# A change to a kernel

A Trainium2 kernel in Tile for eight cores. Each change is traced through the code before it is run; then its result is given, and at the end why.

## The inputs

From the reference program:

~~~python
kernel_name = 'mk_xattn_ffn_d1_seqx_r4_cf50e4'
~~~

The reference program's inputs, by name, type and shape, before any split over the cores:

~~~text
x: bfloat16 [2, 1024, 256]
ctx_1024: bfloat16 [2, 77, 256]
mask_1xSxS2_ff0: bfloat16 [1, 1024, 77]
L0_xattn_kernel_q: bfloat16 [256, 256]
L0_xattn_bias_q: bfloat16 [256]
L0_xattn_kernel_k: bfloat16 [256, 256]
L0_xattn_bias_k: bfloat16 [256]
L0_xattn_kernel_v: bfloat16 [256, 256]
L0_xattn_bias_v: bfloat16 [256]
L0_ffn_gate_w: bfloat16 [256, 32]
L0_ffn_shared_gate_w: bfloat16 [256, 512]
L0_ffn_shared_up_w: bfloat16 [256, 512]
L0_ffn_shared_down_w: bfloat16 [512, 256]
L0_ffn_routed_gate_w: bfloat16 [32, 256, 512]
L0_ffn_routed_up_w: bfloat16 [32, 256, 512]
L0_ffn_routed_down_w: bfloat16 [32, 512, 256]
~~~

## The kernel

This version passes the check below.

~~~python
import contextlib
import concourse.bass as bass
import concourse.tile as tile
from concourse import mybir
BF = mybir.dt.bfloat16
F16 = mybir.dt.float16
F32 = mybir.dt.float32
MD = mybir.dt.float32r
I32 = mybir.dt.int32
U32 = mybir.dt.uint32
ALU = mybir.AluOpType
ACT = mybir.ActivationFunctionType
AX = mybir.AxisListType
DRAM = bass.MemoryType.DRAM
PSUM = bass.MemoryType.PSUM
EIGHT = ("core_a", "core_b", "hbm")
FOUR = ("core_b", "hbm")
GROUP = [list(range(8))]
NR = 5
NX = NR + 3
M64 = 1.5 * 2.0 ** 29
M128 = 1.5 * 2.0 ** 30
NKEY = 77
NK = 78
def input_shard_spec():
    return {
        "x": ("core_a", FOUR, None),
        "ctx_1024": ("core_a", None, None),
        "mask_1xSxS2_ff0": (None, FOUR, None),
    }
def kernel(tc, ins, outs):
    nc = tc.nc
    V, S, G, PE, SP = nc.vector, nc.scalar, nc.gpsimd, nc.tensor, nc.sync
    out = outs[0]
    pidv = nc.vector.partition_id()
    with (
        tc.tile_pool(name="cst", bufs=1) as cst,
        tc.tile_pool(name="wk", bufs=1) as wk,
        tc.tile_pool(name="rot", bufs=2) as rot,
        tc.tile_pool(name="dram", bufs=1, space=DRAM) as dp,
        tc.tile_pool(name="ps", bufs=2, space=PSUM) as ps,
        tc.manual_schedule(),
    ):
        def load(eng, shape, src, name, pool=cst):
            t = pool.tile(shape, BF, name=name)
            eng.dma_start(out=t[:], in_=src)
            return t
        wq = load(SP, [128, 2, 256], ins["L0_xattn_kernel_q"][:].rearrange("(k p) d -> p k d", p=128), "wq")
        ctx = load(SP, [NKEY, 256], ins["ctx_1024"][0], "ctx")
        wkk = load(SP, [128, 2, 256], ins["L0_xattn_kernel_k"][:].rearrange("(k p) d -> p k d", p=128), "wkk")
        x = load(SP, [128, 2, 256], ins["x"][0].rearrange("(t p) f -> p t f", p=128), "x")
        wv = load(SP, [128, 2, 256], ins["L0_xattn_kernel_v"][:].rearrange("(k p) d -> p k d", p=128), "wv")
        bvr = load(SP, [1, 256], ins["L0_xattn_bias_v"][:].unsqueeze(0), "bvr")
        mask = load(SP, [128, 2, NKEY], ins["mask_1xSxS2_ff0"][0].rearrange("(t p) f -> p t f", p=128), "mask")
        gw = load(SP, [128, 2, 32], ins["L0_ffn_gate_w"][:].rearrange("(k p) e -> p k e", p=128), "gw")
        sg = load(SP, [128, 2, 512], ins["L0_ffn_shared_gate_w"][:].rearrange("(k p) i -> p k i", p=128), "sg")
        su = load(SP, [128, 2, 512], ins["L0_ffn_shared_up_w"][:].rearrange("(k p) i -> p k i", p=128), "su")
        sd = load(SP, [128, 4, 256], ins["L0_ffn_shared_down_w"][:].rearrange("(k p) i -> p k i", p=128), "sd")
        rg = cst.tile([128, NR, 2, 512], BF, name="rg")
        ru = cst.tile([128, NR, 2, 512], BF, name="ru")
        rd = cst.tile([128, NR, 4, 256], BF, name="rd")
        pids = nc.sync.partition_id()
        def routed_load(r, names="gud", expert=None):
            e = pids * 4 + r if expert is None else expert
            for n in names:
                dst, src, k = {"g": (rg, "L0_ffn_routed_gate_w", 2), "u": (ru, "L0_ffn_routed_up_w", 2),
                               "d": (rd, "L0_ffn_routed_down_w", 4)}[n]
                SP.dma_start(out=dst[:, r], in_=ins[src][bass.ds(e, 1)].rearrange("o (k p) i -> p (o k) i", p=128))
        routed_load(0)
        routed_load(1)
        tinyo = wk.tile([128, 2], F32, name="tinyo")
        tiny = wk.tile([128, 2], F32, name="tiny")
        V.memset(tiny[:], 0.0)
        S.activation(tinyo[:], tiny[:], ACT.Exp)
        onesb = cst.tile([128, 128], BF, name="onesb")
        V.memset(onesb[:], 1.0)
        V.tensor_copy(tiny[:, 0:1], onesb[:, bass.ds(pidv, 1)])
        ident = cst.tile([128, 128], BF, name="ident")
        G.affine_select(out=ident[:], in_=onesb[:], compare_op=ALU.is_equal, fill=0.0, base=0,
                        pattern=[[-1, 128]], channel_multiplier=1)
        bkc = load(G, [128, 2], ins["L0_xattn_bias_k"][:].rearrange("(k p) -> p k", p=128), "bkc")
        bq = load(G, [128, 2], ins["L0_xattn_bias_q"][:].rearrange("(k p) -> p k", p=128), "bq")
        bvc = load(G, [128, 2], ins["L0_xattn_bias_v"][:].rearrange("(k p) -> p k", p=128), "bvc")
        negc = cst.tile([128, 2], BF, name="negc")
        V.memset(negc[:], -1.0 / 256.0)
        mhalf = cst.tile([128, 2], F32, name="mhalf")
        V.memset(mhalf[:], -0.5)
        ctxT = wk.tile([128, 2, NK], BF, name="ctxT")
        V.memset(ctxT[:, :, NKEY:NK], 0.0)
        p = wk.tile([128, 2, NK], MD, name="p")
        V.memset(p[:].bitcast(F32)[:, :, NKEY:NK], 0.0)
        identf = cst.tile([128, 128], MD, name="identf")
        V.tensor_copy(identf[:], ident[:])
        PARTS = ((0, 6), (6, 12), (12, 16))
        A1x = [wk.tile([128, 128, b - a], BF, name=f"A1x{a}") for a, b in PARTS]
        for A, (a, b) in zip(A1x[:2], PARTS):
            S.activation(A[:, 64:128], onesb[:, 0:64].unsqueeze(2).to_broadcast([128, 64, b - a]), ACT.Copy, scale=0.0)
        V.memset(A1x[2][:, 64:128], 0.0)
        ipi = cst.tile([128, 128], I32, name="ipi")
        G.iota(ipi[:], pattern=[[1, 128]], base=0, channel_multiplier=0)
        zerob = cst.tile([128, 128], BF, name="zerob")
        G.memset(zerob[:], 0.0)
        ntri = cst.tile([128, 128], BF, name="ntri")
        G.affine_select(out=ntri[:], in_=zerob[:], compare_op=ALU.is_gt, fill=-1.0, base=0,
                        pattern=[[1, 128]], channel_multiplier=-1)
        none = cst.tile([128, 128], BF, name="none")
        G.memset(none[:], -1.0)
        bkf = wk.tile([128, 2], F32, name="bkf")
        G.tensor_scalar(bkf[:], bkc[:], 1.0 / 16.0, None, op0=ALU.mult)
        tki = cst.tile([128, 16], I32, name="tki")
        G.iota(tki[:], pattern=[[128, 8], [1024, 2]], base=0, channel_multiplier=1)
        x8i = cst.tile([128, 8], I32, name="x8i")
        G.iota(x8i[:], pattern=[[32, 4], [8, 2]], base=0, channel_multiplier=0)
        m8 = cst.tile([128, 32, 8], F32, name="m8")
        iof = cst.tile([128, 32], F32, name="iof")
        tkf = cst.tile([128, 16], F32, name="tkf")
        iop = cst.tile([128, 128, 8], BF, name="iop")
        t1i = cst.tile([128, 8, 4], I32, name="t1i")
        id4 = wk.tile([128, 4], F32, name="id4")
        xall = dp.tile([2048, 256], BF, name="xall")
        mall = wk.tile([128, 8, 36], F16, name="mall")
        sall = wk.tile([128, 8, 2], F32, name="sall")
        dall = dp.tile([4 * 1024 + 4 * 512, 256], BF, name="dall")
        fall = [wk.tile([128, 8, 256], BF, name=f"fall{t}") for t in range(2)]
        cc = tc.collective(replica_groups=GROUP, sems=6 + NX, shared_outs=[
            xall[:], mall[:], sall[:], dall[:], fall[0][:], fall[1][:]]).__enter__()
        sems = list(cc.sems)
        def bcast(dst, src, pattern, acquire):
            sem = sems.pop()
            inc = cc.remote_dma_broadcast_einops(dst, src, remote_sem=sem, repeat=pattern)
            cc.wait_inc(sem, inc, acquire=[acquire])
        def small(shape, dtype=F32, name="sm", tag="sm"):
            return ps.tile(shape, dtype, name=name, tag=tag)
        def fill(dst, n):
            for _ in range(n):
                PE.matmul(dst, lhsT=onesb[:, :dst.shape[0]], rhs=onesb[:, :dst.shape[-1]], start=True, stop=True)
        wps = small([128, 128], F32, "wps", tag="d")
        fill(wps[:], 18)
        wmp = small([128, 2], F32, "wmp", tag="g")
        for j in range(2):
            for k in range(2):
                PE.matmul(wmp[:, j:j + 1], lhsT=wq[:, k, j * 128:(j + 1) * 128], rhs=negc[:, 0:1],
                          start=k == 0, stop=k == 1)
        ctp = small([128, 2, 80], BF, "ctp")
        for k in range(2):
            PE.transpose(ctp[:, k, :NKEY], ctx[:, k * 128:(k + 1) * 128], ident[:NKEY, :NKEY])
        wqps = [small([128, 256], BF, "wqp", tag="ud"[j]) for j in range(2)]
        for j in range(2):
            for k in range(2):
                PE.transpose(wqps[j][:, k * 128:(k + 1) * 128], wq[:, k, j * 128:(j + 1) * 128], ident[:])
        wmn = wk.tile([128, 2], F32, name="wmn")
        wqT = wk.tile([128, 2, 256], MD, name="wqT")
        V.tensor_copy(wmn[:], wmp[:])
        S.copy(ctxT[:, :, :NKEY], ctp[:, :, :NKEY])
        S.activation(wqT[:, 0, :], wqps[0][:], ACT.Identity, bias=wmn[:, 0:1])
        V.tensor_scalar(wqT[:, 1, :], wqps[1][:], wmn[:, 1:2], None, op0=ALU.add)
        kpps = [small([128, NK], F32, "kpp", tag="gu"[j]) for j in range(2)]
        fill(kpps[0][:], 1)
        for j in range(2):
            for k in range(2):
                PE.matmul(kpps[j][:], lhsT=wkk[:, k, j * 128:(j + 1) * 128], rhs=ctxT[:, k, :],
                          start=k == 0, stop=k == 1)
        xp = small([128, 2, 256], BF, "xp")
        Ap = small([128, 2, NK], F32, "Ap", tag="d")
        fill(Ap[:].rearrange("p a b -> p (a b)")[:, 0:128], 3)
        for k in range(2):
            for t in range(2):
                PE.transpose(xp[:, k, t * 128:(t + 1) * 128], x[:, t, k * 128:(k + 1) * 128], ident[:])
        fill(Ap[:].rearrange("p a b -> p (a b)")[:, 0:128], 1)
        st1 = wk.tile([128, 2, 6], F32, name="st1")
        mv1 = wk.tile([128, 2, 2], F32, name="mv1")
        xT = wk.tile([128, 2, 256], BF, name="xT")
        kpT = [wk.tile([128, NK], MD, name=f"kpT{j}") for j in range(2)]
        S.activation(kpT[0][:], kpps[0][:], ACT.Identity, bias=bkf[:, 0:1], scale=1.0 / 16.0)
        V.tensor_scalar(kpT[1][:], kpps[1][:], 1.0 / 16.0, bkf[:, 1:2], op0=ALU.mult, op1=ALU.add)
        V.bn_stats(st1[:, 0, :], x[:, 0, :])
        V.bn_stats(st1[:, 1, :], x[:, 1, :])
        S.copy(xT[:], xp[:])
        for t in range(2):
            V.bn_aggr(mv1[:, t, :], st1[:, t, :])
        ve1 = wk.tile([128, 2], F32, name="ve1")
        V.tensor_scalar(ve1[:], mv1[:, :, 1], 1e-5, None, op0=ALU.add)
        bqb = wk.tile([128, 2, 128], MD, name="bqb")
        G.tensor_copy(bqb[:], bq[:].unsqueeze(2).to_broadcast([128, 2, 128]))
        bvf = wk.tile([128, 2], F32, name="bvf")
        G.tensor_copy(bvf[:], bvc[:])
        rstd1 = wk.tile([128, 2], F32, name="rstd1")
        G.tensor_tensor(rstd1[:], ve1[:], mhalf[:], op=ALU.pow)
        xc = wk.tile([128, 2, 256], F32, name="xc")
        for t in range(2):
            G.tensor_scalar(xc[:, t, :], x[:, t, :], mv1[:, t, 0:1], None, op0=ALU.subtract)
        G.tensor_scalar(iop[:], ipi[:].unsqueeze(2).to_broadcast([128, 128, 8]), -63.5, None, op0=ALU.add)
        G.memset(m8[:], 1.0)
        G.memset(m8[:, :, 0:1], 0.0)
        G.iota(t1i[:], pattern=[[128, 8], [1024, 4]], base=64, channel_multiplier=0)
        for k in range(2):
            for j in range(2):
                PE.matmul(Ap[:, k, :], lhsT=wqT[:, j, k * 128:(k + 1) * 128], rhs=kpT[j][:],
                          start=j == 0, stop=j == 1)
        gsp = small([128, 32], F32, "gsp", tag="d")
        for k in range(2):
            PE.matmul(gsp[:], lhsT=onesb[:], rhs=gw[:, k, :], start=k == 0, stop=k == 1)
        S.copy(iof[:], ipi[:, 0:32])
        S.copy(tkf[:], tki[:])
        gc = wk.tile([128, 2, 32], MD, name="gc")
        gch = wk.tile([128, 2, 2, 32], BF, name="gch")
        for k in range(2):
            V.scalar_tensor_tensor(gc[:, k, :], in0=gsp[:], scalar=-1.0 / 256.0, in1=gw[:, k, :],
                                   op0=ALU.mult, op1=ALU.add)
        ccp = small([128, NK], F32, "ccp", tag="g")
        for j in range(2):
            PE.matmul(ccp[:], lhsT=bqb[:, j, :], rhs=kpT[j][:], start=j == 0, stop=j == 1)
        Ah = wk.tile([128, 2, NK], BF, name="Ah")
        Al = wk.tile([128, 2, NK], BF, name="Al")
        S.copy(Ah[:], Ap[:])
        V.tensor_tensor(Al[:], Ap[:], Ah[:], op=ALU.subtract)
        cm = wk.tile([128, 2, NKEY], F32, name="cm")
        V.tensor_tensor(cm[:], mask[:], ccp[:, :NKEY].unsqueeze(1).to_broadcast([128, 2, NKEY]), op=ALU.add)
        vtp = small([128, 2, NK], F32, "vtp", tag="u")
        for j in range(2):
            for k in range(2):
                PE.matmul(vtp[:, j, :], lhsT=wv[:, k, j * 128:(j + 1) * 128], rhs=ctxT[:, k, :],
                          start=k == 0, stop=k == 1)
        vpT = wk.tile([128, 2, NK], MD, name="vpT")
        for j in range(2):
            S.activation(vpT[:, j, :], vtp[:, j, :], ACT.Identity, bias=bvf[:, j:j + 1])
        lgps = [small([128, NK], F32, "lgp") for t in range(2)]
        vpp = small([NK, 256], F32, "vpp", tag="g")
        fill(vpp[:, 0:128], 6)
        for t in range(2):
            for n, part in enumerate((Ah, Al)):
                for k in range(2):
                    PE.matmul(lgps[t][:], lhsT=xT[:, k, t * 128:(t + 1) * 128], rhs=part[:, k, :],
                              start=n == 0 and k == 0, stop=n == 1 and k == 1)
        for k in range(2):
            PE.matmul(vpp[:], lhsT=ctxT[:, k, :], rhs=wv[:, k, :], start=k == 0, stop=False)
        PE.matmul(vpp[:], lhsT=onesb[:1, :NK], rhs=bvr[:], start=False, stop=True)
        ptps = [small([NK, 128], F32, "ptp", tag="du"[t]) for t in range(2)]
        fill(ptps[0][:], 4)
        vgp = small([NK, 32], F32, "vgp", tag="g")
        for k in range(2):
            PE.matmul(vgp[:], lhsT=vpT[:, k, :], rhs=gc[:, k, :], start=k == 0, stop=k == 1)
        vgx = wk.tile([NK, 32], MD, name="vgx")
        psm = wk.tile([128, 2], F32, name="psm")
        lg = wk.tile([128, 2, NKEY], F32, name="lg")
        nmx = wk.tile([128, 2], F32, name="nmx")
        rsm = wk.tile([128, 2], F32, name="rsm")
        pT = wk.tile([NK, 2, 128], MD, name="pT")
        def logits(t):
            V.scalar_tensor_tensor(lg[:, t, :], in0=lgps[t][:, :NKEY], scalar=rstd1[:, t:t + 1], in1=cm[:, t, :],
                                   op0=ALU.mult, op1=ALU.add)
            if t == 0:
                V.tensor_copy(gch[:, 0], gc[:].bitcast(F32))
            else:
                V.tensor_tensor(gch[:, 1], gc[:].bitcast(F32), gch[:, 0], op=ALU.subtract)
            V.tensor_reduce(nmx[:, t:t + 1], lg[:, t, :], axis=AX.X, op=ALU.max, negate=True)
        def expo(t):
            S.activation(p[:, t, :NKEY], lg[:, t, :], ACT.Exp, bias=nmx[:, t:t + 1], scale=1.0,
                         accum_out=psm[:, t:t + 1])
        logits(0)
        logits(1)
        fill(ptps[0][:], 4)
        xgp = small([128, 2, 32], F32, "xgp", tag="sm")
        for t in range(2):
            for n in range(2):
                for k in range(2):
                    PE.matmul(xgp[:, t, :], lhsT=xT[:, k, t * 128:(t + 1) * 128], rhs=gch[:, n, k, :],
                              start=n == 0 and k == 0, stop=n == 1 and k == 1)
        xg = wk.tile([128, 2, 32], F32, name="xg")
        expo(0)
        S.copy(vgx[:], vgp[:])
        expo(1)
        S.copy(xg[:], xgp[:])
        vst = wk.tile([NK, 6], F32, name="vst")
        vmv = wk.tile([NK, 2], F32, name="vmv")
        vpx = wk.tile([NK, 258], MD, name="vpx")
        nvm = wk.tile([NK, 1], F32, name="nvm")
        V.bn_stats(vst[:], vpp[:])
        PE.matmul(ptps[0][:], lhsT=p[:, 0, :], rhs=identf[:], start=True, stop=True)
        PE.matmul(ptps[1][:], lhsT=p[:, 1, :], rhs=identf[:], start=True, stop=True)
        V.tensor_copy(pT[:, 0, :], ptps[0][:])
        V.reciprocal(rsm[:, 0:1], psm[:, 0:1])
        V.bn_aggr(vmv[:], vst[:])
        V.tensor_copy(pT[:, 1, :], ptps[1][:])
        V.tensor_scalar(nvm[:], vmv[:, 0:1], -1.0, None, op0=ALU.mult)
        V.reciprocal(rsm[:, 1:2], psm[:, 1:2])
        rtps = [small([128, 32], F32, "rtp", tag=("u", "sm")[t]) for t in range(2)]
        rl = wk.tile([128, 2, 32], F32, name="rl")
        mx8 = wk.tile([128, 2, 8], F32, name="mx8")
        ix8 = wk.tile([128, 2, 8], U32, name="ix8")
        def router(t):
            V.scalar_tensor_tensor(rl[:, t, :], in0=rtps[t][:], scalar=rsm[:, t:t + 1], in1=xg[:, t, :],
                                   op0=ALU.mult, op1=ALU.add)
        for t in range(2):
            PE.matmul(rtps[t][:], lhsT=pT[:, t, :], rhs=vgx[:], start=True, stop=True)
        router(0)
        S.activation(vpx[:, 0:256], vpp[:], ACT.Identity, bias=nvm[:, 0:1])
        V.tensor_copy(vpx[:, 256:258], vmv[:, 0:1].to_broadcast([NK, 2]))
        V.max(mx8[:, 0, :], rl[:, 0, :])
        router(1)
        V.max_index(ix8[:, 0, :], mx8[:, 0, :], rl[:, 0, :])
        V.max(mx8[:, 1, :], rl[:, 1, :])
        V.max_index(ix8[:, 1, :], mx8[:, 1, :], rl[:, 1, :])
        meta = wk.tile([128, 36], F16, name="meta")
        oh = wk.tile([128, 2, 32], BF, name="oh")
        V.tensor_tensor(oh[:], ix8[:, :, 0].unsqueeze(2).to_broadcast([128, 2, 32]),
                        iof[:].unsqueeze(1).to_broadcast([128, 2, 32]), op=ALU.is_equal)
        V.tensor_copy(meta[:, 0:2], ix8[:, :, 0])
        V.tensor_copy(id4[:], iof[:, bass.ds(pidv * 4, 4)])
        xb = cst.tile([128, 8], F32, name="xb")
        V.tensor_scalar(xb[:], x8i[:], id4[:, 0:1], 16.0, op0=ALU.add, op1=ALU.mult)
        ops_ = []
        fps3 = small([128, 128], F32, "fps3", tag="u")
        fill(fps3[:], 8)
        for t in range(2):
            op_ = small([128, 258], F32, "op_", tag="gd"[t])
            ops_.append(op_)
            PE.matmul(op_[:], lhsT=pT[:, t, :], rhs=vpx[:], start=True, stop=True)
        fill(fps3[:], 6)
        lrp = small([128, 3, 32], F32, "lrp", tag="u")
        PE.matmul(lrp[:, 0, :], lhsT=ntri[:], rhs=oh[:, 0, :], start=True, stop=False)
        PE.matmul(lrp[:, 0, :], lhsT=none[:], rhs=oh[:, 1, :], start=False, stop=True)
        PE.matmul(lrp[:, 1, :], lhsT=ntri[:], rhs=oh[:, 1, :], start=True, stop=True)
        PE.matmul(lrp[:, 2, :], lhsT=onesb[:], rhs=oh[:, 0, :], start=True, stop=False)
        PE.matmul(lrp[:, 2, :], lhsT=onesb[:], rhs=oh[:, 1, :], start=False, stop=True)
        fps = small([128, 128], F32, "fps")
        fill(fps[:], 56)
        x2 = wk.tile([128, 2, 256], F32, name="x2")
        x2b = wk.tile([128, 2, 256], BF, name="x2b")
        sq = wk.tile([128, 2, 256], BF, name="sq")
        vs2 = wk.tile([128, 2], F32, name="vs2")
        m2 = wk.tile([128, 2], F32, name="m2")
        def res2(t):
            V.scalar_tensor_tensor(x2[:, t, :], in0=ops_[t][:, 0:256], scalar=rsm[:, t:t + 1], in1=xc[:, t, :],
                                   op0=ALU.mult, op1=ALU.add)
            S.copy(x2b[:, t, :], x2[:, t, :])
        S.copy(meta[:, 4:36], lrp[:, 2, :])
        res2(0)
        lrj = wk.tile([128, 2, 32], F32, name="lrj")
        V.scalar_tensor_tensor(lrj[:], in0=lrp[:, 0:2, :], scalar=-63.5, in1=oh[:], op0=ALU.add, op1=ALU.mult)
        with nc.allow_low_precision(reason="one term is not zero, a multiple of 1/2 below 1024"):
            V.tensor_reduce(meta[:, 2:4], lrj[:], axis=AX.X, op=ALU.add)
        bcast(mall[:], meta[:], "R p f -> S p R f", mall[:])
        xv = xall[:].rearrange("(t c p) f -> t p c f", t=2, p=128)
        bcast(xv[0], x2b[:, 0:1, :], "R p a f -> S p (R a) f", xv[0])
        res2(1)
        bcast(xv[1], x2b[:, 1:2, :], "R p a f -> S p (R a) f", xv[1])
        G.memset(rg[0:1, 2, 0, 0:1], 0.0)
        routed_load(2, "g")
        for t in range(2):
            V.scalar_tensor_tensor(m2[:, t:t + 1], in0=ops_[t][:, 256:257], scalar=rsm[:, t:t + 1],
                                   in1=mv1[:, t, 0:1], op0=ALU.mult, op1=ALU.add)
        r5 = wk.tile([128, 8, 2, 5], F32, name="r5")
        S.activation(sq[:, 0, :], x2[:, 0, :], ACT.Square, accum_out=vs2[:, 0:1])
        S.copy(r5[:, :, :, 4], mall[:, :, 2:4])
        S.activation(sq[:, 1, :], x2[:, 1, :], ACT.Square, accum_out=vs2[:, 1:2])
        c32 = wk.tile([128, 32, 8], F32, name="c32")
        S.copy(c32[:], mall[:, :, 4:36].rearrange("p c e -> p e c"))
        ve2 = wk.tile([128, 2], F32, name="ve2")
        G.tensor_scalar(ve2[:], vs2[:], 1.0 / 256.0, 1e-5, op0=ALU.mult, op1=ALU.add)
        rstd2 = wk.tile([128, 2], F32, name="rstd2")
        G.tensor_tensor(rstd2[:], ve2[:], mhalf[:], op=ALU.pow)
        zz = wk.tile([128, 2], F32, name="zz")
        G.tensor_tensor(zz[:], mx8[:, :, 0], rstd2[:], op=ALU.mult)
        th = wk.tile([128, 2], F32, name="th")
        S.activation(th[:], zz[:], ACT.Tanh, scale=0.5)
        hb = [wk.tile([128, 256], BF, name=f"hb{t}") for t in range(2)]
        S.activation(hb[0][:], x2[:, 0, :], ACT.Copy, scale=rstd2[:, 0:1])
        sc = wk.tile([128, 2], F32, name="sc")
        G.tensor_scalar(sc[:], th[:], 1.0, 0.5, op0=ALU.add, op1=ALU.mult)
        G.tensor_tensor(sc[:], sc[:], rstd2[:], op=ALU.mult)
        G.memset(ru[0:1, 2, 0, 0:1], 0.0)
        routed_load(2, "u")
        bcast(sall[:], sc[:], "R p f -> S p R f", sall[:])
        G.memset(rg[0:1, 3, 0, 0:1], 0.0)
        routed_load(3, "g")
        S.activation(tinyo[:], hb[0][:, 0:2], ACT.Silu)
        cn4 = wk.tile([128, 4, 8], F32, name="cn4")
        oh4 = wk.tile([128, 8, 2, 4], F32, name="oh4")
        inc4 = wk.tile([128, 4, 8], F32, name="inc4")
        oh4f = oh4[:].rearrange("p c t e -> p (c t) e")
        w0 = wk.tile([128, 16, 4], F32, name="w0")
        rk = wk.tile([128, 16], F32, name="rk")
        b128 = wk.tile([128, 16], F32, name="b128")
        pos = wk.tile([128, 16], BF, name="pos")
        R0 = wk.tile([128, 16, 4], F16, name="R0")
        M = wk.tile([128, 16, 4], F32, name="M")
        Rs = wk.tile([128, 16, 4], F16, name="Rs")
        b4 = b128[:].unsqueeze(2).to_broadcast([128, 16, 4])
        V.tensor_copy(cn4[:], mall[:, :, bass.ds(pidv * 4 + 4, 4)].rearrange("p c e -> p e c"))
        V.tensor_tensor(oh4[:], mall[:, :, 0:2].unsqueeze(3).to_broadcast([128, 8, 2, 4]),
                        id4[:].unsqueeze(1).unsqueeze(1).to_broadcast([128, 8, 2, 4]), op=ALU.is_equal)
        V.tensor_tensor_scan(inc4[:].rearrange("p e c -> p (e c)"), m8[:, 0:4, :].rearrange("p e c -> p (e c)"),
                             cn4[:].rearrange("p e c -> p (e c)"), 0.0, op0=ALU.mult, op1=ALU.add)
        V.tensor_tensor(w0[:], oh4f, tkf[:].unsqueeze(2).to_broadcast([128, 16, 4]), op=ALU.mult)
        V.tensor_tensor(r5[:, :, :, 0:4], inc4[:].rearrange("p e c -> p c e").unsqueeze(2).to_broadcast([128, 8, 2, 4]),
                        oh4[:], op=ALU.mult)
        V.tensor_reduce(rk[:], r5[:].rearrange("p c t e -> p (c t) e"), axis=AX.X, op=ALU.add)
        V.tensor_scalar(b128[:], rk[:], M128, M128, op0=ALU.add, op1=ALU.subtract)
        V.tensor_tensor(pos[:], rk[:], b128[:], op=ALU.subtract)
        V.scalar_tensor_tensor(R0[:], in0=b4, scalar=0.0, in1=w0[:], op0=ALU.is_equal, op1=ALU.mult)
        def a1_part(A, pos_, n, w=128):
            a, b = PARTS[n]
            V.tensor_tensor(A[n][:, 0:w], iop[:, 0:w, 0:b - a], pos_[:, a:b].unsqueeze(1).to_broadcast([128, w, b - a]),
                            op=ALU.is_equal)
        def bycol(dst, A, R):
            for (a, b), An in zip(PARTS, A):
                for c in range(a, b):
                    PE.matmul(dst[:], lhsT=An[:, :, c - a], rhs=R[:, c, :], start=c == 0, stop=c == 15)
        A1 = [wk.tile([128, 128, b - a], BF, name=f"A1{a}") for a, b in PARTS]
        for n in range(3):
            a1_part(A1, pos, n)
        fps2 = small([128, 128], F32, "fps")
        ixp = small([128, 4], F32, "ixp")
        bycol(ixp, A1, R0)
        e32 = wk.tile([128, 32, 8], F32, name="e32")
        V.tensor_tensor_scan(e32[:].rearrange("p e c -> p (e c)"), m8[:].rearrange("p e c -> p (e c)"),
                             c32[:].rearrange("p e c -> p (e c)"), 0.0, op0=ALU.mult, op1=ALU.add)
        idx = wk.tile([128, 4], U32, name="idx")
        V.tensor_copy(idx[:], ixp[:])
        V.scalar_tensor_tensor(M[:], in0=b4, scalar=0.0, in1=oh4f, op0=ALU.is_equal, op1=ALU.mult)
        n32 = wk.tile([128, 32], F32, name="n32")
        v32 = wk.tile([128, 32], F32, name="v32")
        y32 = wk.tile([128, 32], F32, name="y32")
        V.tensor_scalar(n32[:], e32[:, :, 7], -96.5, M64, op0=ALU.add, op1=ALU.add)
        V.tensor_scalar(n32[:], n32[:], M64, 0.0, op0=ALU.subtract, op1=ALU.max)
        V.tensor_tensor_scan(v32[:], onesb[:, 0:32], n32[:], 0.0, op0=ALU.mult, op1=ALU.add)
        V.tensor_tensor(Rs[:].rearrange("p (c t) e -> p c t e", t=2), M[:].rearrange("p (c t) e -> p c t e", t=2),
                        sall[:].unsqueeze(3).to_broadcast([128, 8, 2, 4]), op=ALU.mult)
        gts = {}
        def width(r):
            return 128 if r < 4 else 64
        def gather(r, ix):
            Gt = rot.tile([width(r), 256], BF, name="Gt" if r < 4 else "Gx", bufs=4 if r < 4 else 1)
            G.indirect_dma_start(out=Gt[:], out_offset=None, in_=xall[:],
                                 in_offset=bass.IndirectOffsetOnAxis(ap=ix, axis=0))
            gts[r] = Gt
        for r, gate, n in ((0, ru[0:1, 3, 0, 0:1], (3, "u")), (1, rd[0:1, 2, 0, 0:1], (2, "d")),
                           (2, rd[0:1, 3, 0, 0:1], (3, "d")), (3, None, None)):
            gather(r, idx[:, r:r + 1])
            if gate is not None:
                G.memset(gate, 0.0)
                routed_load(*n)
        class Block:
            def find(self, j):
                self.j = j
                eo = rot.tile([128, 32], F32, name="eo")
                V.tensor_scalar(eo[:], v32[:], xb[:, 2 * j:2 * j + 1], None, op0=ALU.is_le)
                if j == 0:
                    V.tensor_tensor(y32[:], v32[:], n32[:], op=ALU.subtract)
                self.eos = rot.tile([128, 1], F32, name="eos")
                V.tensor_reduce(self.eos[:], eo[:], axis=AX.X, op=ALU.add)
                self.eoi = rot.tile([128, 1], I32, name="eoi")
                V.tensor_scalar(self.eoi[:], self.eos[:], 31.0, None, op0=ALU.min)
                ohx = rot.tile([128, 32], F32, name="ohx")
                V.tensor_scalar(ohx[:], iof[:], self.eos[:, 0:1], None, op0=ALU.is_equal)
                self.ohx = ohx
            def sums(self):
                ohx = self.ohx
                xx = rot.tile([128, 9, 32], F32, name="xx")
                V.tensor_tensor(xx[:, 0:8, :], e32[:].rearrange("p e c -> p c e"),
                                ohx[:].unsqueeze(1).to_broadcast([128, 8, 32]), op=ALU.mult)
                V.tensor_tensor(xx[:, 8, :], y32[:], ohx[:], op=ALU.mult)
                self.x9 = rot.tile([128, 9], F32, name="x9")
                V.tensor_reduce(self.x9[:], xx[:], axis=AX.X, op=ALU.add)
            def place(self):
                j = self.j
                self.pos = rot.tile([128, 16], BF, name="posx")
                rx = rot.tile([128, 8, 2], F32, name="rx")
                om = rot.tile([128, 8, 2], F32, name="om")
                bx = rot.tile([128, 8, 2], F32, name="bx")
                bt = rot.tile([128, 1], F32, name="bt")
                V.tensor_tensor(rx[:], mall[:, :, 2:4], self.x9[:, 0:8].unsqueeze(2).to_broadcast([128, 8, 2]), op=ALU.add)
                V.tensor_scalar(om[:], mall[:, :, 0:2], self.eos[:, 0:1], None, op0=ALU.is_equal)
                V.tensor_tensor(bt[:], xb[:, 2 * j + 1:2 * j + 2], self.x9[:, 8:9], op=ALU.subtract)
                V.tensor_scalar(bx[:], rx[:], 32.0, M64, op0=ALU.add, op1=ALU.add)
                V.tensor_scalar(bx[:], bx[:], M64, None, op0=ALU.subtract)
                V.tensor_tensor(self.pos[:], rx[:].rearrange("p c t -> p (c t)"), bx[:].rearrange("p c t -> p (c t)"),
                                op=ALU.subtract)
                V.scalar_tensor_tensor(om[:], in0=bx[:], scalar=bt[:, 0:1], in1=om[:], op0=ALU.is_equal, op1=ALU.mult)
                self.R = rot.tile([128, 16, 2], F16, name="Rx")
                omf = om[:].rearrange("p c t -> p (c t)")
                V.tensor_tensor(self.R[:, :, 0], omf, tkf[:], op=ALU.mult)
                V.tensor_tensor(self.R[:, :, 1], omf, sall[:].rearrange("p c t -> p (c t)"), op=ALU.mult)
                self.A = A1x
            def part(self, n):
                a1_part(self.A, self.pos, n, 64)
            def columns(self):
                self.ixx = small([128, 2], F32, "ixx")
                bycol(self.ixx, self.A, self.R)
            def out(self, r):
                ix = rot.tile([64, 1], U32, name="ixu")
                V.tensor_copy(ix[:], self.ixx[0:64, 0:1])
                V.tensor_copy(scs[0:64, 4:5], self.ixx[0:64, 1:2])
                gather(r, ix[:])
            def load(self):
                ev = nc.sync.value_load(self.eoi[0:1, 0:1], min_val=0, max_val=31)
                routed_load(4, expert=ev)
        def ffn_gu(xT_, wg, wu, w=128):
            gp = ps.tile([128, 4, w], F32, name="gp", tag="g")
            up = ps.tile([128, 4, w], F32, name="up", tag="u")
            for m in range(4):
                for k in range(2):
                    PE.matmul(gp[:, m, :], lhsT=wg(k, m), rhs=xT_[:, k, :], start=k == 0, stop=k == 1)
            for m in range(4):
                for k in range(2):
                    PE.matmul(up[:, m, :], lhsT=wu(k, m), rhs=xT_[:, k, :], start=k == 0, stop=k == 1)
            return gp, up
        def ffn_h(gp, up, w=128):
            gs = rot.tile([128, 4, w], BF, name=f"gs{w}", bufs=3 if w == 128 else 1)
            S.activation(gs[:], gp[:], ACT.Silu)
            hT = rot.tile([128, 4, w], BF, name=f"hT{w}", bufs=4 if w == 128 else 1)
            V.tensor_tensor(hT[:], gs[:], up[:], op=ALU.mult)
            return hT
        def ffn_d(hT, wd, w=128):
            dps = small([w, 256], F32, "dps", tag="d")
            for m in range(4):
                PE.matmul(dps[:], lhsT=hT[:, m, :], rhs=wd(m), start=m == 0, stop=m == 3)
            return dps
        h2T = wk.tile([128, 2, 2, 128], BF, name="h2T")
        def h2_(t):
            h2p = small([128, 2, 128], BF, "h2p")
            for k in range(2):
                PE.transpose(h2p[:, k, :], hb[t][:, k * 128:(k + 1) * 128], ident[:])
            S.copy(h2T[:, t], h2p[:])
        h2_(0)
        scs = wk.tile([128, NR], F32, name="scs")
        dgs = [wk.tile([128, 128], F16, name=f"dg{r}") for r in range(NR)]
        def mkdg(r):
            w = width(r)
            S.activation(dgs[r][0:w, 0:w], ident[0:w, 0:w], ACT.Copy, scale=scs[0:w, r:r + 1])
        basef = wk.tile([128, 2, 256], F32, name="basef")
        def base(t, dps):
            V.scalar_tensor_tensor(basef[:, t, :], in0=dps[:], scalar=m2[:, t:t + 1], in1=x2[:, t, :],
                                   op0=ALU.add, op1=ALU.add)
        fill(fps2[:], 12)
        ixs = small([128, 4], F32, "ixs")
        bycol(ixs, A1, Rs)
        sw = (lambda k, m: sg[:, k, m * 128:(m + 1) * 128], lambda k, m: su[:, k, m * 128:(m + 1) * 128])
        sgu = ffn_gu(h2T[:, 0, :, :], *sw)
        blk = Block()
        blk.find(0)
        V.tensor_copy(scs[:, 0:4], ixs[:])
        blk.sums()
        toti = wk.tile([128, 1], I32, name="toti")
        S.copy(toti[:], v32[:, 31:32])
        blk.load()
        mkdg(0)
        mkdg(1)
        blk.place()
        for n in range(3):
            blk.part(n)
        shT = ffn_h(*sgu)
        tab = wk.tile([128, 3, 32], F32, name="tab")
        ow = wk.tile([128, 2, 3, 32], F32, name="ow")
        owr = wk.tile([128, 2, 3], F32, name="owr")
        ork = wk.tile([128, 2], F32, name="ork")
        ob = wk.tile([128, 2], F32, name="ob")
        od = wk.tile([128, 2], F32, name="od")
        orow = wk.tile([128, 2], U32, name="orow")
        def own_tab():
            V.tensor_copy(tab[:, 0, :], e32[:, :, bass.ds(pidv, 1)].rearrange("p e o -> p (e o)"))
            G.tensor_copy(tab[:, 1, :], t1i[:].rearrange("p a b -> p (a b)"))
            G.tensor_scalar(tab[:, 2, :], y32[:], 3968.0 + 64.0, None, op0=ALU.add)
            G.tensor_tensor(ow[:], oh[:].unsqueeze(2).to_broadcast([128, 2, 3, 32]),
                            tab[:].unsqueeze(1).to_broadcast([128, 2, 3, 32]), op=ALU.mult)
        own_ops = [
            lambda: V.tensor_reduce(owr[:], ow[:], axis=AX.X, op=ALU.add),
            lambda: V.tensor_tensor(ork[:], owr[:, :, 0], meta[:, 2:4], op=ALU.add),
            lambda: V.tensor_scalar(ob[:], ork[:], M128, M128, op0=ALU.add, op1=ALU.subtract),
            lambda: V.tensor_tensor(od[:], owr[:, :, 2], owr[:, :, 1], op=ALU.subtract),
            lambda: V.scalar_tensor_tensor(od[:], in0=ob[:], scalar=0.0, in1=od[:], op0=ALU.is_gt, op1=ALU.mult),
            lambda: V.tensor_tensor(od[:], od[:], owr[:, :, 1], op=ALU.add),
            lambda: V.scalar_tensor_tensor(od[:], in0=ork[:], scalar=-0.5, in1=od[:], op0=ALU.add, op1=ALU.add),
            lambda: V.tensor_copy(orow[:], od[:]),
        ]
        def own(n):
            for _ in range(min(n, len(own_ops))):
                own_ops.pop(0)()
        gTs, gus, hTs = {}, {}, {}
        def tp_(r):
            w = width(r)
            tp = small([128, 2, w], F32, "tp")
            for k in range(2):
                PE.matmul(tp[:, k, :], lhsT=gts[r][:, k * 128:(k + 1) * 128], rhs=dgs[r][0:w, 0:w], start=True, stop=True)
            gT = rot.tile([128, 2, w], BF, name=f"gT{w}", bufs=3 if r < 4 else 1)
            S.copy(gT[:], tp[:])
            gTs[r] = gT
        def gu_(r):
            gus[r] = ffn_gu(gTs[r], lambda k, m: rg[:, r, k, m * 128:(m + 1) * 128],
                            lambda k, m: ru[:, r, k, m * 128:(m + 1) * 128], width(r))
        def h_(r):
            hTs[r] = ffn_h(*gus[r], width(r))
        def d_(r, j=0):
            w = width(r)
            dps = ffn_d(hTs[r], lambda m: rd[:, r, m, :], w)
            dsb = rot.tile([w, 256], BF, name=f"dsb{w}", bufs=3 if r < 4 else 1)
            S.copy(dsb[:], dps[:])
            first = r * 1024 + j * 512
            drow = dall[first:first + 8 * w, :]
            bcast(drow.rearrange("(c p) f -> p c f", p=w), dsb[:].unsqueeze(1), "R p o f -> S p (R o) f", drow)
        def more():
            nblk = nc.values_load(toti[0:1, 0:1], min_val=0, max_val=2048)
            with contextlib.ExitStack() as stack:
                for j in range(1, 4):
                    stack.enter_context(tc.If(nblk > 512 * j))
                    blk = Block()
                    blk.find(j)
                    blk.sums()
                    blk.load()
                    blk.place()
                    for n in range(3):
                        blk.part(n)
                    blk.columns()
                    blk.out(4)
                    mkdg(4)
                    tp_(4)
                    gu_(4)
                    h_(4)
                    d_(4, j)
        fill(fps2[:], 2)
        tp_(0)
        mkdg(2)
        mkdg(3)
        gu_(0)
        h_(0)
        tp_(1)
        blk.columns()
        blk.out(4)
        mkdg(4)
        for r in range(NR):
            if r + 2 < 4:
                tp_(r + 2)
            if r + 1 < NR:
                gu_(r + 1)
                h_(r + 1)
            if r == 1:
                own_tab()
            if r == 2:
                tp_(4)
            d_(r)
            if r > 1:
                own(4)
        base(0, ffn_d(shT, lambda m: sd[:, m, :]))
        more()
        S.activation(hb[1][:], x2[:, 1, :], ACT.Copy, scale=rstd2[:, 1:2])
        h2_(1)
        base(1, ffn_d(ffn_h(*ffn_gu(h2T[:, 1, :, :], *sw)), lambda m: sd[:, m, :]))
        own(99)
        Fs = []
        for t in range(2):
            F = rot.tile([128, 256], BF, name="F")
            Fs.append(F)
            G.indirect_dma_start(out=F[:], out_offset=None, in_=dall[:],
                                 in_offset=bass.IndirectOffsetOnAxis(ap=orow[:, t:t + 1], axis=0))
        for t in range(2):
            fin = rot.tile([128, 256], BF, name="fin")
            V.tensor_tensor(fin[:], Fs[t][:], basef[:, t, :], op=ALU.add)
            bcast(fall[t][:], fin[:], "R p f -> S p R f", fall[t][:])
            SP.dma_start(out=out[:].flatten_outer_dims().rearrange("(c t p) f -> t p c f", t=2, p=128)[t],
                         in_=fall[t][:])
~~~

## The check

Each version is built for the chip and then run in the instruction-level simulator with its race detector on. The run must end, and the outputs must be finite and agree with the reference within bounds. A version can fail by a data race, a semaphore race, a deadlock, NaN or inf, wrong values, a read of memory that it has not written, or a refusal by the build. The simulator fills memory that was never written with NaN and refuses most reads of bytes that still belong to an earlier tile. Tile gives a tile its slot at its first write; tiles of one tag take their slots in the order in which the code first writes them, while other ready work may be reordered; a deadlock over slots is found when the kernel is built.

## Change 1, to the kernel above

~~~diff
--- before.py
+++ after.py
@@ -444,32 +444,32 @@
         class Block:
             def find(self, j):
                 self.j = j
-                eo = rot.tile([128, 32], F32, name="eo")
+                eo = rot.tile([128, 32], F32, name="eo", bufs=4)
                 V.tensor_scalar(eo[:], v32[:], xb[:, 2 * j:2 * j + 1], None, op0=ALU.is_le)
                 if j == 0:
                     V.tensor_tensor(y32[:], v32[:], n32[:], op=ALU.subtract)
-                self.eos = rot.tile([128, 1], F32, name="eos")
+                self.eos = rot.tile([128, 1], F32, name="eos", bufs=4)
                 V.tensor_reduce(self.eos[:], eo[:], axis=AX.X, op=ALU.add)
-                self.eoi = rot.tile([128, 1], I32, name="eoi")
+                self.eoi = rot.tile([128, 1], I32, name="eoi", bufs=4)
                 V.tensor_scalar(self.eoi[:], self.eos[:], 31.0, None, op0=ALU.min)
-                ohx = rot.tile([128, 32], F32, name="ohx")
+                ohx = rot.tile([128, 32], F32, name="ohx", bufs=4)
                 V.tensor_scalar(ohx[:], iof[:], self.eos[:, 0:1], None, op0=ALU.is_equal)
                 self.ohx = ohx
             def sums(self):
                 ohx = self.ohx
-                xx = rot.tile([128, 9, 32], F32, name="xx")
+                xx = rot.tile([128, 9, 32], F32, name="xx", bufs=4)
                 V.tensor_tensor(xx[:, 0:8, :], e32[:].rearrange("p e c -> p c e"),
                                 ohx[:].unsqueeze(1).to_broadcast([128, 8, 32]), op=ALU.mult)
                 V.tensor_tensor(xx[:, 8, :], y32[:], ohx[:], op=ALU.mult)
-                self.x9 = rot.tile([128, 9], F32, name="x9")
+                self.x9 = rot.tile([128, 9], F32, name="x9", bufs=4)
                 V.tensor_reduce(self.x9[:], xx[:], axis=AX.X, op=ALU.add)
             def place(self):
                 j = self.j
-                self.pos = rot.tile([128, 16], BF, name="posx")
-                rx = rot.tile([128, 8, 2], F32, name="rx")
-                om = rot.tile([128, 8, 2], F32, name="om")
-                bx = rot.tile([128, 8, 2], F32, name="bx")
-                bt = rot.tile([128, 1], F32, name="bt")
+                self.pos = rot.tile([128, 16], BF, name="posx", bufs=4)
+                rx = rot.tile([128, 8, 2], F32, name="rx", bufs=4)
+                om = rot.tile([128, 8, 2], F32, name="om", bufs=4)
+                bx = rot.tile([128, 8, 2], F32, name="bx", bufs=4)
+                bt = rot.tile([128, 1], F32, name="bt", bufs=4)
                 V.tensor_tensor(rx[:], mall[:, :, 2:4], self.x9[:, 0:8].unsqueeze(2).to_broadcast([128, 8, 2]), op=ALU.add)
                 V.tensor_scalar(om[:], mall[:, :, 0:2], self.eos[:, 0:1], None, op0=ALU.is_equal)
                 V.tensor_tensor(bt[:], xb[:, 2 * j + 1:2 * j + 2], self.x9[:, 8:9], op=ALU.subtract)
@@ -478,7 +478,7 @@
                 V.tensor_tensor(self.pos[:], rx[:].rearrange("p c t -> p (c t)"), bx[:].rearrange("p c t -> p (c t)"),
                                 op=ALU.subtract)
                 V.scalar_tensor_tensor(om[:], in0=bx[:], scalar=bt[:, 0:1], in1=om[:], op0=ALU.is_equal, op1=ALU.mult)
-                self.R = rot.tile([128, 16, 2], F16, name="Rx")
+                self.R = rot.tile([128, 16, 2], F16, name="Rx", bufs=4)
                 omf = om[:].rearrange("p c t -> p (c t)")
                 V.tensor_tensor(self.R[:, :, 0], omf, tkf[:], op=ALU.mult)
                 V.tensor_tensor(self.R[:, :, 1], omf, sall[:].rearrange("p c t -> p (c t)"), op=ALU.mult)
@@ -544,12 +544,8 @@
         blk.sums()
         toti = wk.tile([128, 1], I32, name="toti")
         S.copy(toti[:], v32[:, 31:32])
-        blk.load()
         mkdg(0)
         mkdg(1)
-        blk.place()
-        for n in range(3):
-            blk.part(n)
         shT = ffn_h(*sgu)
         tab = wk.tile([128, 3, 32], F32, name="tab")
         ow = wk.tile([128, 2, 3, 32], F32, name="ow")
@@ -620,20 +616,26 @@
                     d_(4, j)
         fill(fps2[:], 2)
         tp_(0)
+        more()
+        blk.load()
+        blk.place()
         mkdg(2)
         mkdg(3)
         gu_(0)
+        for n in range(3):
+            blk.part(n)
         h_(0)
         tp_(1)
-        blk.columns()
-        blk.out(4)
-        mkdg(4)
         for r in range(NR):
             if r + 2 < 4:
                 tp_(r + 2)
             if r + 1 < NR:
                 gu_(r + 1)
                 h_(r + 1)
+            if r == 0:
+                blk.columns()
+                blk.out(4)
+                mkdg(4)
             if r == 1:
                 own_tab()
             if r == 2:
@@ -642,7 +644,6 @@
             if r > 1:
                 own(4)
         base(0, ffn_d(shT, lambda m: sd[:, m, :]))
-        more()
         S.activation(hb[1][:], x2[:, 1, :], ACT.Copy, scale=rstd2[:, 1:2])
         h2_(1)
         base(1, ffn_d(ffn_h(*ffn_gu(h2T[:, 1, :, :], *sw)), lambda m: sd[:, m, :]))
~~~

### Trace

1. The diff, in order.
 - `find`: `eo`, `eos`, `eoi`, `ohx` get `bufs=4` (SBUF pool `rot`, previously 2).
 - `sums`: `xx`, `x9` get `bufs=4`.
 - `place`: `posx`, `rx`, `om`, `bx`, `bt`, `Rx` get `bufs=4`.
 - After `S.copy(toti[:], v32[:, 31:32])`: `blk.load()`, `blk.place()` and the `blk.part(n)` loop are removed.
 - After `tp_(0)`: `more()`, `blk.load()`, `blk.place()` are added; the parts go after `gu_(0)`.
 - `blk.columns()`, `blk.out(4)`, `mkdg(4)` move from after `tp_(1)` into trip r = 0 of the loop, after `h_(1)`.
 - The old `more()` after `base(0, ...)` is removed.

2. Names read early. Does `more()` read anything written only later? It reads `toti`, `v32`, `xb`, `iof`, `e32`, `y32`, `mall`, `sall`, `tkf`, `iop`, `A1x`, `ident`, `scs`, `xall`. `y32` is written only under `if j == 0`, and `blk.find(0)` stays ahead of `more()`. `toti` is copied ahead of it. `A1x[:, 64:128]` was zeroed at the start, and the parts write columns 0:64. Python closures are ready too: `gts`, `gTs`, `gus`, `hTs`, `d_` and `tp_` are all defined before the call. Everything has its writer first.

3. The Python name `blk`. Does the `blk = Block()` inside `more` replace the outer one? It is assigned in the function, so it is local. The outer `blk` still has `j = 0`, its `eos`, `eoi` and `x9` when `blk.load()` and `blk.place()` follow.

4. Slots held across `more()`. The outer block keeps `eos`, `eoi` and `x9` alive, since `load` and `place` read them afterwards. First writes run j = 0, 1, 2, 3. With four slots each takes its own: j = 0 slot 0, j = 1 slot 1, j = 2 slot 2, j = 3 slot 3. No write of j = 2 or 3 needs the slot of j = 0, whose release lies after the conditional. For `posx`, `rx`, `om`, `bx`, `bt` and `Rx` the order is 1, 2, 3, 0, again four tiles in four slots. `eo`, `ohx` and `xx` of j = 0 are already consumed. No cycle through these tags.

5. Tags that did not grow. `ixu` has two slots, and its order is now j = 1, 2, 3, main. j = 3 needs the slot of j = 1, whose last reader is the gather of j = 1, earlier inside the outer conditional. Main needs the slot of j = 2, also consumed. `Gx`, `gT64`, `gs64`, `hT64` and `dsb64` have one slot each: `Gx` is read by `tp_(4)`, `gT64` by `gu_(4)`, `hT64` and `dsb64` by `d_(4, j)`, all inside the same block body. Each block therefore finishes its uses before the next first write. Nothing of width 64 is live when `more()` begins, because main's `out(4)` now comes later.

6. Width-128 tiles live across `more()`: `gT128` of `tp_(0)` (one of three), `shT` (one of four `hT128`), `gts[0..3]` (four `Gt`). The body of `more()` allocates none of these tags, so nothing inside waits for them.

7. PSUM at `more()`. Tags `sm`, `d`, `g`, `u` have two slots each, eight banks in total. `fill(fps2[:], 2)` is the last use of `fps2`; `ixs` was copied into `scs`; `sgu` was consumed by `shT = ffn_h(*sgu)`; `tp` of `tp_(0)` is consumed by `S.copy(gT[:], tp[:])`, written before `more()`. So all eight are released by earlier instructions. Inside, `ixx` and `tp` use `sm`, `gp` uses `g`, `up` uses `u`, `dps` uses `d`, each evacuated in the body. No holder waits on a later instruction.

8. Main pipeline after `more()`. Trace order: `load`, `place`, `mkdg(2)`, `mkdg(3)`, `gu_(0)`, parts, `h_(0)`, `tp_(1)`. Trip r = 0: `tp_(2)`, `gu_(1)`, `h_(1)`, `columns`, `out(4)`, `mkdg(4)`, `d_(0)`. The `sm` tag takes tp1, tp2, ixx: ixx needs tp1's slot, freed by a ScalarE copy earlier in order. `columns` on TensorE waits for the parts, which sit on VectorE before `h_(0)` and wait on `place`. `gT128` takes gT0, gT1, gT2, three slots. No wait points forward.

9. Later trips. r = 1: `tp_(3)` takes gT0's slot, freed by `gu_(0)`; then `gu_(2)`, `h_(2)`: `hT128` holds shT, h0, h1, h2, four slots. r = 2: `gu_(3)`, `h_(3)` needs h0's slot, freed by `d_(0)`. `tp_(4)` reads `gts[4]` and `dgs[4]`. Are these those of main? `blk.out(4)` and `mkdg(4)` ran in trip 0, so they replaced whatever `more()` left in `gts[4]`, `scs[0:64, 4:5]` and `dgs[4]`. r = 3: `gu_(4)`, `h_(4)`. r = 4: `d_(4)`, with j = 0. The indices close.

10. Expert weights of slot 4. `more()` loads `rg/ru/rd[:, 4]` up to three times before main's `blk.load()` loads them again. Main's matmuls therefore see block 0's expert, and each block's matmuls see their own load, because each body runs `load` before `gu_(4)` and `d_`. The rewrite against earlier reads is an ordinary dependency on one tile, for which Tile emits the wait. `A1x` is rewritten likewise: j = 1, 2, 3, then main's parts before main's `columns`. Order right.

11. Semaphores. `sems=6 + NX` is 14. Pops: mall, xall twice, sall = 4; `more()` 3; `d_` for r = 0..4 five; fall 2. Total 14. Each is used once, so moving `more()` only changes which one each broadcast gets, identically in every core's program. Do all cores take the same branches? `toti` comes from `v32`, built from `c32`, the copied counts in `mall`, which every core received from all eight. Same value, same branches, so no peer is left waiting.

12. Cross-core order. Does a conditional body need something a peer sends only after its own conditional? Its gather reads `xall`, its R reads `sall`, both received before. Its own broadcast waits on the peers' same broadcast. No dependence on the later `d_` broadcasts.

13. `dall` rows. Block j writes from 4096 + 512j, 512 rows: 4608, 5120, 5632 to 6143, within 6144 rows. Main block 0 writes 4096 to 4607. These are disjoint, and the final gathers through `orow` still follow all of them. Rows of an untaken j are not addressed, since the table gives block positions below the total that `toti` counts.

14. Space. Growth is two extra slots per tag: `xx` 2304 bytes, `eo` and `ohx` 256 each, the rest under 1 KiB, near 4 KiB per partition. The largest tiles, `rg`, `ru` and `rd`, are 10240 bytes each, and the others are a few KiB at most. The Trainium skill's SBUF page gives about 208 KiB usable; the limit is not near.

15. PSUM conflicts and operands. No new operand or engine appears: the moved instructions are unchanged. GpSimd still reads nothing in PSUM. Tiles of different tags sit in different banks, and reuse of one is ordered by its release.

16. Weighing. The riskiest new access is the outer block's read of `eoi`, `eos` and `x9` after three other blocks have taken tiles of the same tags; `bufs=4` closes it. Second is the reuse of `dsb64` and `rg/ru/rd[:, 4]` after the conditional, closed by tracked dependencies on tiles and by each body consuming its tiles. No fault was found, so the forecast is a pass, with residual risk in how waits cross the end of a conditional.

Verdict before the run: it passes the check (chance of passing: 77 in 100).

### Result

The version passed the check.

## Why change 1 passed

A near version deadlocked:

~~~text
concourse.bass_interp.DeadlockException: Deadlock detected!
Tile eos_736 (needed by I-733, BassTileConditionalBlock from kernel.py::600) is waiting for a slot of tag 'eos' (without tag= or offset=, a tile's tag is its name) of pool 'rot' (bufs=2); only 1 of that tag's slots is held (by eos_685), but this control-flow block can't start until as many are free as its body uses.
If the tiles on a line above must be live at the same time, raise bufs= for their tag or give some of them another tag.
Core 0, ins I-1049, InstTensorLoad from kernel.py::497 deadlocked waiting for instruction I-733, BassTileConditionalBlock from kernel.py::600 to start in instruction I-1049
[cut]
~~~

From that version to this one (the hunks that bear on the fault; one other is left out):

~~~diff
--- before.py
+++ after.py
@@ -445,30 +445,30 @@
             def find(self, j):
                 self.j = j
-                eo = rot.tile([128, 32], F32, name="eo")
+                eo = rot.tile([128, 32], F32, name="eo", bufs=4)
                 V.tensor_scalar(eo[:], v32[:], xb[:, 2 * j:2 * j + 1], None, op0=ALU.is_le)
                 if j == 0:
                     V.tensor_tensor(y32[:], v32[:], n32[:], op=ALU.subtract)
-                self.eos = rot.tile([128, 1], F32, name="eos")
+                self.eos = rot.tile([128, 1], F32, name="eos", bufs=4)
                 V.tensor_reduce(self.eos[:], eo[:], axis=AX.X, op=ALU.add)
-                self.eoi = rot.tile([128, 1], I32, name="eoi")
+                self.eoi = rot.tile([128, 1], I32, name="eoi", bufs=4)
                 V.tensor_scalar(self.eoi[:], self.eos[:], 31.0, None, op0=ALU.min)
-                ohx = rot.tile([128, 32], F32, name="ohx")
+                ohx = rot.tile([128, 32], F32, name="ohx", bufs=4)
                 V.tensor_scalar(ohx[:], iof[:], self.eos[:, 0:1], None, op0=ALU.is_equal)
                 self.ohx = ohx
             def sums(self):
                 ohx = self.ohx
-                xx = rot.tile([128, 9, 32], F32, name="xx")
+                xx = rot.tile([128, 9, 32], F32, name="xx", bufs=4)
                 V.tensor_tensor(xx[:, 0:8, :], e32[:].rearrange("p e c -> p c e"),
                                 ohx[:].unsqueeze(1).to_broadcast([128, 8, 32]), op=ALU.mult)
                 V.tensor_tensor(xx[:, 8, :], y32[:], ohx[:], op=ALU.mult)
-                self.x9 = rot.tile([128, 9], F32, name="x9")
+                self.x9 = rot.tile([128, 9], F32, name="x9", bufs=4)
                 V.tensor_reduce(self.x9[:], xx[:], axis=AX.X, op=ALU.add)
             def place(self):
                 j = self.j
-                self.pos = rot.tile([128, 16], BF, name="posx")
-                rx = rot.tile([128, 8, 2], F32, name="rx")
-                om = rot.tile([128, 8, 2], F32, name="om")
-                bx = rot.tile([128, 8, 2], F32, name="bx")
-                bt = rot.tile([128, 1], F32, name="bt")
+                self.pos = rot.tile([128, 16], BF, name="posx", bufs=4)
+                rx = rot.tile([128, 8, 2], F32, name="rx", bufs=4)
+                om = rot.tile([128, 8, 2], F32, name="om", bufs=4)
+                bx = rot.tile([128, 8, 2], F32, name="bx", bufs=4)
+                bt = rot.tile([128, 1], F32, name="bt", bufs=4)
                 V.tensor_tensor(rx[:], mall[:, :, 2:4], self.x9[:, 0:8].unsqueeze(2).to_broadcast([128, 8, 2]), op=ALU.add)
                 V.tensor_scalar(om[:], mall[:, :, 0:2], self.eos[:, 0:1], None, op0=ALU.is_equal)
~~~

The riskiest point is moving `more()` between `blk.find(0)`/`blk.sums()` and `blk.load()`/`blk.place()`. Across the conditional the outer block still holds `eos`, `eoi` and `x9`: `place` reads `self.eos[:, 0:1]` and `self.x9`, and `load` reads `self.eoi[0:1, 0:1]`, all after `more()`.

The body traces `blk.find(j)` for j = 1, 2, 3, so it first writes three `eos` tiles. The message states the deciding rule: a control-flow block "can't start until as many are free as its body uses". With `bufs=2`, one slot held by `eos_685`, the outer block's tile, since `blk.find(0)` is the only code that writes an `eos` ahead of the block, leaves one free, fewer than the body uses. The block waits, while the load from `kernel.py::497`, likely the `value_load` in `blk.load()`, waits for the block to start. That load reads `eoi`, not `eos`, but the last read of `eos_685`, in `blk.place()`, stands behind the block too, so the wait closes on itself.

`self.eos = rot.tile([128, 1], F32, name="eos", bufs=4)` leaves three free beside the held one. The same change on `eoi` and `x9` covers the other two held tiles. In the kernel before the change, `more()` came after the outer block's reads, so two slots sufficed.

On a chip. No chip run of this version is shown, and a pass in the simulator leaves that open.

The trace in hindsight. The forecast was right. Step 4 decided it: the outer `eos`, `eoi` and `x9` stay live, and one plus the three blocks' tiles fit four slots. It argued tile by tile; the message's rule is reservation at the block's start, which the same count meets.

Step 12 is false at "Its own broadcast waits on the peers' same broadcast": `cc.wait_inc`, called here with only `acquire=`, executes nothing and holds no engine, inside a conditional too. This core's later accesses to those rows of `dall`, such as the gathers through `orow`, wait for the count. The step's conclusion stands. Step 6 counts `gts[0]` as live across `more()`, but its only reader, `tp_(0)`, comes earlier; that changes nothing in the outcome.

Step 14's "near 4 KiB per partition" is a fair estimate: the two extra slots hold `xx` 2304 bytes, `eo` and `ohx` 256 each, and small tiles under 1 KiB unpadded, which totals below 4 KiB before padding.

In the simulator, the pass settles the residual doubt about waits at the conditional for the paths that this run took.

To carry over. When a conditional block is moved between a tile's write and its last read, count the slots its body takes for each tag plus those held across it, against `bufs`. Here four slots cover one held `eos` and the body's three tiles. The body's three tiles had shared two slots before the change, so the runs do not show that three slots would have been too few.
